# Double-buffering the window sums in PSUM and deferring their accumulation by one step in the edge loop

A Trainium2 kernel in raw Bass, reviewed for correctness before it was run.

## The reference

~~~python
import numpy as np
import jax
import jax.numpy as jnp
def _softmax(x, axis=-1):
    return jax.nn.softmax(x, axis=axis)
def _gelu(x):
    return jax.nn.gelu(x, approximate=True)
def _silu(x):
    return jax.nn.silu(x)
def _sigmoid(x):
    return jax.nn.sigmoid(x)
def _layernorm(x, axis=-1, eps=1e-05):
    m = jnp.mean(x, axis=axis, keepdims=True)
    v = jnp.var(x, axis=axis, keepdims=True)
    return (x - m) / jnp.sqrt(v + eps)
def _scatter_add(tgt, idx, src, axis=0):
    return tgt.at[idx].add(src)
def _segment_sum(src, seg, n):
    return jax.ops.segment_sum(src, seg, n)
kernel_name = 'mk_gnn_resnorm_d2_gnn_r8_c67527'
def setup_inputs(seed: int=0):
    np.random.seed(seed)
    _w = jnp.asarray
    def _rec_inputs():
        import jax
        import jax.numpy as jnp
        _gk = jax.random.key(seed)
        x = -0.000202 + 1 * jax.random.normal(jax.random.fold_in(_gk, 1), (6250, 128), jnp.float32)
        src = jax.random.randint(jax.random.fold_in(_gk, 2), (200000,), 0, 6250, jnp.int32)
        dst = jnp.minimum((6250 * jax.random.uniform(jax.random.fold_in(_gk, 3), (200000,)) ** 2.0).astype(jnp.int32), 49999)
        _o = jnp.argsort(dst, stable=True)
        src = src[_o]
        dst = dst[_o]
        edge_attr_64 = -0.000128692 + 0.999872 * jax.random.normal(jax.random.fold_in(_gk, 12), (200000, 64), jnp.float32)
        return (x, src, dst, edge_attr_64)
    x, src, dst, edge_attr_64 = _rec_inputs()
    def _L0_gnn_setup():
        import jax, jax.numpy as jnp
        import numpy as np
        N = 6250
        E = 80000
        F_NODE = 128
        F_EDGE = 64
        BN_EPS = 1e-05
        key = jax.random.key(seed)
        ks = jax.random.split(key, 13)
        def lin(k, fan_in, shape):
            b = 1.0 / np.sqrt(fan_in)
            return jax.random.uniform(k, shape, jnp.float32, -b, b)
        return {'node_feats': jax.random.normal(ks[0], (N, F_NODE), jnp.float32), 'edge_feats': jax.random.normal(ks[1], (E, F_EDGE), jnp.float32), 'src': jax.random.randint(ks[2], (E,), 0, N, jnp.int64), 'dst': jax.random.randint(ks[3], (E,), 0, N, jnp.int64), 'W_e': lin(ks[4], F_EDGE, (F_EDGE, F_NODE)), 'b_e': lin(ks[5], F_EDGE, (F_NODE,)), 'eps': jnp.zeros((1,), jnp.float32), 'W1': lin(ks[6], F_NODE, (F_NODE, 2 * F_NODE)), 'b1': lin(ks[7], F_NODE, (2 * F_NODE,)), 'gamma': jnp.ones((2 * F_NODE,), jnp.float32), 'beta': jnp.zeros((2 * F_NODE,), jnp.float32), 'W2': lin(ks[8], 2 * F_NODE, (2 * F_NODE, F_NODE)), 'b2': lin(ks[9], 2 * F_NODE, (F_NODE,))}
    _L0_gnn_all = _L0_gnn_setup()
    _L0_gnn_in = {k: v for k, v in _L0_gnn_all.items() if k in ('W_e', 'b_e', 'eps', 'W1', 'b1', 'gamma', 'beta', 'W2', 'b2')}
    del _L0_gnn_all
    def _L1_gnn_setup():
        import jax, jax.numpy as jnp
        import numpy as np
        N_NODES = 6250
        N_EDGES = 75000
        IN_DIM = 128
        HID = 128
        key = jax.random.key(seed)
        ks = jax.random.split(key, 8)
        x = jax.random.normal(ks[0], (N_NODES, IN_DIM), dtype=jnp.float32)
        edge_index = jax.random.randint(ks[1], (2, N_EDGES), 0, N_NODES, dtype=jnp.int64)
        def lin(k, fan_in, fan_out):
            s = 1.0 / np.sqrt(fan_in)
            kw, kb = jax.random.split(k)
            W = jax.random.uniform(kw, (fan_in, fan_out), jnp.float32, -s, s)
            b = jax.random.uniform(kb, (fan_out,), jnp.float32, -s, s)
            return (W, b)
        W0, b0 = lin(ks[2], IN_DIM, HID)
        W1, b1 = lin(ks[3], HID, HID)
        W2, b2 = lin(ks[4], HID, HID)
        return {'x': x, 'edge_index': edge_index, 'W0': W0, 'b0': b0, 'W1': W1, 'b1': b1, 'W2': W2, 'b2': b2}
    _L1_gnn_all = _L1_gnn_setup()
    _L1_gnn_in = {k: v for k, v in _L1_gnn_all.items() if k in ('W0', 'b0', 'W1', 'b1', 'W2', 'b2')}
    del _L1_gnn_all
    return {'x': x, 'src': src, 'dst': dst, 'edge_attr_64': edge_attr_64, 'L0_gnn_W_e': _L0_gnn_in['W_e'], 'L0_gnn_b_e': _L0_gnn_in['b_e'], 'L0_gnn_eps': _L0_gnn_in['eps'], 'L0_gnn_W1': _L0_gnn_in['W1'], 'L0_gnn_b1': _L0_gnn_in['b1'], 'L0_gnn_gamma': _L0_gnn_in['gamma'], 'L0_gnn_beta': _L0_gnn_in['beta'], 'L0_gnn_W2': _L0_gnn_in['W2'], 'L0_gnn_b2': _L0_gnn_in['b2'], 'L1_gnn_W0': _L1_gnn_in['W0'], 'L1_gnn_b0': _L1_gnn_in['b0'], 'L1_gnn_W1': _L1_gnn_in['W1'], 'L1_gnn_b1': _L1_gnn_in['b1'], 'L1_gnn_W2': _L1_gnn_in['W2'], 'L1_gnn_b2': _L1_gnn_in['b2']}
def reference(x, src, dst, edge_attr_64, L0_gnn_W_e, L0_gnn_b_e, L0_gnn_eps, L0_gnn_W1, L0_gnn_b1, L0_gnn_gamma, L0_gnn_beta, L0_gnn_W2, L0_gnn_b2, L1_gnn_W0, L1_gnn_b0, L1_gnn_W1, L1_gnn_b1, L1_gnn_W2, L1_gnn_b2):
    import jax
    import jax.numpy as jnp
    def _L0_gnn_ref(node_feats, edge_feats, src, dst, W_e, b_e, eps, W1, b1, gamma, beta, W2, b2):
        import jax, jax.numpy as jnp
        import numpy as np
        N = 6250
        E = 80000
        F_NODE = 128
        F_EDGE = 64
        BN_EPS = 1e-05
        n = node_feats.shape[0]
        e = edge_feats @ W_e + b_e
        m = jax.nn.relu(e + node_feats[src])
        agg = jax.ops.segment_sum(m, dst, num_segments=n)
        h = agg + (1.0 + eps) * node_feats
        z = h @ W1 + b1
        mu = jnp.mean(z, axis=0)
        var = jnp.mean(jnp.square(z - mu), axis=0)
        z = (z - mu) * jax.lax.rsqrt(var + BN_EPS) * gamma + beta
        z = jax.nn.relu(z)
        return z @ W2 + b2
    def _L1_gnn_ref(x, edge_index, W0, b0, W1, b1, W2, b2):
        import jax, jax.numpy as jnp
        import numpy as np
        N_NODES = 6250
        N_EDGES = 75000
        IN_DIM = 128
        HID = 128
        n = x.shape[0]
        loops = jnp.arange(n, dtype=edge_index.dtype)
        src = jnp.concatenate([edge_index[0], loops])
        dst = jnp.concatenate([edge_index[1], loops])
        deg = jax.ops.segment_sum(jnp.ones(src.shape[0], x.dtype), dst, num_segments=n)
        dinv = jnp.where(deg > 0, jax.lax.rsqrt(deg), 0.0)
        norm = dinv[src] * dinv[dst]
        def gcn_layer(h, W, b):
            hw = h @ W
            msg = hw[src] * norm[:, None]
            agg = jax.ops.segment_sum(msg, dst, num_segments=n)
            return agg + b
        h = x
        for W, b in ((W0, b0), (W1, b1), (W2, b2)):
            h = jax.nn.relu(gcn_layer(h, W, b))
        return h
    edge_index = jnp.stack([src, dst])
    x = _layernorm(x + _L0_gnn_ref(x, edge_attr_64, src, dst, L0_gnn_W_e, L0_gnn_b_e, L0_gnn_eps, L0_gnn_W1, L0_gnn_b1, L0_gnn_gamma, L0_gnn_beta, L0_gnn_W2, L0_gnn_b2), axis=-1)
    x = _layernorm(x + _L1_gnn_ref(x, edge_index, L1_gnn_W0, L1_gnn_b0, L1_gnn_W1, L1_gnn_b1, L1_gnn_W2, L1_gnn_b2), axis=-1)
    return x
_drawn_inputs = setup_inputs
def setup_inputs(seed=0):
    import zlib
    import numpy as np
    out = dict(_drawn_inputs(seed))
    spreads = {'L0_gnn_gamma': (1.0, 0.2), 'L0_gnn_beta': (0.0, 0.1)}
    factors = {'L0_gnn_b1': 64.0,
     'L1_gnn_W0': 8.0,
     'L1_gnn_b0': 8.0,
     'L1_gnn_W1': 6.159,
     'L1_gnn_b1': 3.551,
     'L1_gnn_W2': 2.772,
     'L1_gnn_b2': 3.028}
    for name, (base, spread) in spreads.items():
        noise = np.random.default_rng([zlib.crc32(name.encode()), seed]).standard_normal(out[name].shape)
        drawn = base * np.exp(spread * noise) if base else spread * noise
        out[name] = jnp.asarray(drawn.astype(out[name].dtype))
    for name, factor in factors.items():
        out[name] = (out[name] * factor).astype(out[name].dtype)
    return out
~~~

## The kernel before

This version passed the check below.

Parts that the change does not touch are left out, as marked.

~~~python
from contextlib import ExitStack
import concourse.bass as bass
from concourse import mybir
F32 = mybir.dt.float32
F32R = mybir.dt.float32r
BF16 = mybir.dt.bfloat16
F16 = mybir.dt.float16
U8 = mybir.dt.uint8
U16 = mybir.dt.uint16
I32 = mybir.dt.int32
ALU = mybir.AluOpType
ACT = mybir.ActivationFunctionType
AX_X = mybir.AxisListType.X
P = 128
J = 8
GE = P * J
W = 72
R = 4
D = 20
DP = D // 4
HP = 4
HQ = HP // 2
ROWP = HP + 2
XB = 5
RB = 24
LB = 4
RE = 2
RING = 5
BEHIND = 2
ENDS = "DAPDADAPDADAP"
TAKEN = 4
SLOTS = 3
ODD = 5
FLAG_STEP = 20
EARLY = 20
PC = 7
CB = 25
BY_DVE = 4
WIDE = 2
TOP12 = -4096
MAGIC = 12582912.0
NIBBLES = 0x0F0F
ONE_BITS = 127 * 2.0 ** 23
FIELD_BITS = 4 * 2.0 ** 23
FREE_COL = 500
DIAG_AT = 16
DIAG = 184
IN_TABLE = "the tables hold offsets of these banks and blocks, made from node numbers below N"
def cdiv(a, b):
    return -(-a // b)
def build(nc, E, x_flat, x_rows, x_cols, src_slots, src_chunks, dst_rows, dst_slots, dst_chunks, edge_cols, we_rows, be_row, par_cols,
          w1_rows, w2_rows, wg_rows, b2_row, out):
    N, F = out.shape
    FE = edge_cols.shape[1] // 2
    H = w1_rows.shape[1]
    NT = cdiv(N, P)
    NP = NT * P
    NL = N - (NT - 1) * P
    KW = cdiv(N, W)
    NA = max(NP, KW * W) + W
    G = cdiv(E, GE)
    GF = E // GE
    REST = E - GF * GE
    LASTJ = cdiv(REST, P)
    G1 = G - P
    CH = G * J
    NCHK = cdiv(E, P)
    HC = NT * DP
    HB = NT * D
    NBLK = cdiv(N, D)
    LOOPS = NBLK * D
    NPR = cdiv(E, 2 * P)
    PIECES = NT // PC
    NCB = cdiv(NBLK, CB)
    LASTC = N - CB * D * (NCB - 1)
    NB = cdiv(N, 512)
# ... lines 77 to 80 left out
    hws = nc.dram_tensor("hws_scratch", (NP, F), F32)
    x1s = nc.dram_tensor("x1_spill", (NP, F), F32)
    degs = nc.dram_tensor("degree_scratch", (NT, P), F32)
    tscr = nc.dram_tensor("table_scratch", (2 * P, 4 * HP), I32)
    adj = nc.dram_tensor("adjacency", (P, NBLK + 8, HB), U8)
    with ExitStack() as ctx:
        def sb(name, shape, dt=F32):
            return ctx.enter_context(nc.sbuf_tensor(name, shape, dt))
        def sem(name):
            return ctx.enter_context(nc.semaphore(name))
# ... lines 91 to 147 left out
        acc_at = here()
        acc = sb("acc", [P, 2, NA])
        z_at = here()
        z = sb("z", [P, 2, NP])
        hT = z[:, 0, :]
        dinv_r = acc[:, 1, 0:NP]
        zf = z[:, :, :].rearrange("p a n -> p (a n)")
        gath = work[:, 0:R * J * F].rearrange("p (r j f) -> p r j f", r=R, j=J)
        eaT = work[:, 4096:4096 + RE * HP * P].rearrange("p (r j e) -> p r j e", r=RE, j=HP)
        onehot_at = here()
        onehot = sb("onehot", [P, 2, J, W])
        held = sb("held", [P, 2, W])
        dst_r = zf[:, 0:4 * ROWP * P].rearrange("p (t c e) -> p t c e", t=2, c=ROWP).bitcast(I32)
        xf = xn[:, :, :].rearrange("p t f -> p (t f)")
# ... lines 162 to 186 left out
        halves = nc.alloc_sbuf_tensor_at("halves", [P, 2, NT, F], F32R, offset=halves_at)
        rowt = nc.alloc_sbuf_tensor_at("rowt", [P, 2, 512], F32, offset=rowt_at)
        cut = nc.alloc_sbuf_tensor_at("cut", [P, 2, 512], F32, offset=rowt_at + 4096)
        wide = nc.alloc_sbuf_tensor_at("wide", [P, WIDE, PC, CB * D], F32R, offset=wide_at)
        counts = [nc.alloc_sbuf_tensor_at(f"counts{i}", [P, CB, HB], U8, offset=at)
                  for i, at in enumerate((acc_at, z_at + NP * 4))]
        x1b = z[:, 1, :].rearrange("p (t f) -> p t f", t=NT)
        ends_at = (onehot_at, onehot_at + 4 * F * 4, halves_at + 2 * NT * F * 4)
        last_rows = [nc.alloc_sbuf_tensor_at(f"last_rows{i}", [P, 4, F], F32, offset=at) for i, at in enumerate(ends_at)]
        assert 2 * 4 * F * 4 <= 2 * J * W * 4 and ends_at[2] + 4 * F * 4 <= dead_end
        assert halves_at + NT * F * 4 <= xn_at and halves_at + 2 * NT * F * 4 <= dead_end and CB * HB <= NP * 4
        psE0 = ctx.enter_context(nc.psum_tensor("psE0", [P, J, P], F32))
        psA = ctx.enter_context(nc.psum_tensor("psA", [P, 5, 512], F32))
        psS = ctx.enter_context(nc.psum_tensor("psS", [P, 512], F32))
        psT0 = psA[:, 4, :]
        psE = [psE0, psA[:, 0:2, :].rearrange("p b (a e) -> p (b a) e", e=P)]
        psT = [psT0, psA[:, 2, :]]
        ring = psA[:, :, :].rearrange("p b n -> p (b n)")
        win = psS[:, 0:2 * W].rearrange("p (a w) -> p a w", a=2)
        x_in = sem("x_in")
        idx_in = [sem(f"idx_in{i}") for i in range(2)]
        cols_in = sem("cols_in")
        dst_in = sem("dst_in")
        slots_in = sem("slots_in")
        chunks_in = sem("chunks_in")
        we_in = sem("we_in")
        be_in = sem("be_in")
        edge_bias_ok = sem("edge_bias_ok")
        cols_par_in = sem("cols_par_in")
        base_ok = sem("base_ok")
        base_mm = sem("base_mm")
        par_in = sem("par_in")
        const_ok = sem("const_ok")
        passed = sem("passed")
        step = sem("step")
        ident_ok = sem("ident_ok")
        eps_ok = sem("eps_ok")
# ... lines 224 to 243 left out
        held_ok = sem("held_ok")
        win_mm = sem("win_mm")
        win_added = sem("win_added")
        chunk_ok = sem("chunk_ok")
        chunk_mm = sem("chunk_mm")
# ... lines 249 to 310 left out
        N_CONST = 9
        N_PAR = 4
        POOLE = [mybir.EngineType.Pool]
        SPE = [mybir.EngineType.SP]
        ACTE = [mybir.EngineType.Activation]
        PEE = [mybir.EngineType.PE]
        DVEE = [mybir.EngineType.DVE]
        STEP_E, STEP_O, STEP_C, STEP_V, STEP_S = range(5)
# ... lines 319 to 326 left out
        def either(eng, engines, k, general_path):
# ... lines 328 to 331 left out
            with eng.Else():
                apart(eng)
        def columns(g):
            return J if g < GF else LASTJ
        def unit(lay, b, c):
# ... lines 337 to 375 left out
        g_dst = key[:, :].rearrange("p (g j) -> p g j", j=J).bitcast(I32)
        g_rows = gath[:, 0, :, :]
        def general_index_loads(sp, sems, with_src):
            sp.dma_start(g_dst, dst_slots[:, :, :]).then_inc(sems["dst"], 16)
# ... lines 380 to 388 left out
        def general_stage(act, sems, at, g, n):
            act.wait_ge(sems["done"], at * KW + g * KW + 1)
            act.activation(g_stage[0:n, :], idx[0:n, bass.ds(g, 1), :].rearrange("p a j -> p (a j)"), ACT.Copy
                           ).then_inc(sems["stage"], 1)
        def general_gather(gp, sems, table, at, g, n, landed):
            gp.wait_ge(sems["stage"], at + g + 1)
            apart(gp)
            for j in range(J):
                gp.indirect_dma_start(g_rows[0:n, j, :], None, table, bass.IndirectOffsetOnAxis(ap=g_stage[0:n, j:j + 1], axis=0)
                                      ).then_inc(landed, 16)
        def edge_columns(pe, slot, n, halves_done=2):
            for half in range(halves_done):
                pe.matmul(psE0[0:n, 4 * half:4 * half + 4, :].rearrange("p j f -> p (j f)"), ones_b[:, 0:n],
                          edge_bias[:, :, :].rearrange("p j f -> p (j f)"), start=True, stop=True)
                for q in range(2 * half, 2 * half + 2):
                    mm = pe.matmul(psE0[0:n, 2 * q:2 * q + 2, :].rearrange("p j f -> p (j f)"), eaT[:, slot, q, 0:n], we[:, :],
                                   start=False, stop=True, skip_group_check=True)
            return mm
        def general_window_mm(pe, sems, at, g, n, degrees):
            with pe.Fori(0, KW) as k:
                pe.wait_ge(sems["hot"], at * KW + g * KW + k + 1)
                pe.wait_ge(sems["done"], at * KW + g * KW + k + 1)
                for j in range(J):
                    mm = pe.matmul(psS[:, 0:W], g_rows[0:n, j, :], onehot[0:n, 0, j, :], start=(j == 0), stop=(j == J - 1))
                if degrees:
                    high = onehot[0:n, 0, :, :].bitcast(BF16).rearrange("p j (w h) -> p j w h", h=2)
                    for j in range(J):
                        mm = pe.matmul(psS[:, W:2 * W], ones_b[0:n, :], high[:, j, :, 1], start=(j == 0), stop=(j == J - 1))
                mm.then_inc(sems["mm"], 1)
        def general_window_add(ve, sems, at, g, n, both):
            ve.wait_ge(sems["relk"], (at + g) * (KW + 1) + 1)
            ve.tensor_copy(g_relk[0:n, :], rel[0:n, bass.ds(g, 1), :].rearrange("p a j -> p (a j)")).then_inc(sems["relk"], 1)
            with ve.Fori(0, KW) as k:
                ve.wait_ge(sems["relk"], (at + g) * (KW + 1) + k + 2)
                ve.tensor_tensor(onehot[0:n, 0, :, :], g_relk[0:n, :].unsqueeze(2).to_broadcast([n, J, W]),
                                 iota_w[0:n, :].unsqueeze(1).to_broadcast([n, J, W]), ALU.is_equal).then_inc(sems["hot"], 1)
                ve.wait_ge(sems["hot"], at * KW + g * KW + k + 1)
                ve.tensor_scalar(g_relk[0:n, :], g_relk[0:n, :], float(-W), None, ALU.add).then_inc(sems["relk"], 1)
                ve.wait_ge(sems["mm"], at * KW + g * KW + k + 1)
                if both:
                    to, part = acc[:, :, bass.ds(W * k, W)], win
                else:
                    to, part = acc[:, 0, bass.ds(W * k, W)], win[:, 0, :]
                ve.tensor_tensor(to, part, to, ALU.add).then_inc(sems["done"], 1)
        def general_sum_sp(sp):
            general_index_loads(sp, sem_s, False)
            sp.wait_ge(win_added, G)
            sp.dma_start(acc[:, 0, 0:NP], x_cols[:, :]).then_inc(sem_s["cols"], 16)
            def body(g, n):
                sp.wait_ge(sem_s["done"], g * KW + 1)
                part = edge_cols[bass.ds(g, 1), :, :, :].rearrange("a k j p -> k (a j p)")
                sp.dma_start(eaT[:, 0, :, :].rearrange("k j p -> k (j p)"), part).then_inc(sem_s["ea"], 16)
            general_groups(sp, body)
            sp.wait_ge(sem_s["done"], G * KW + 1)
        def general_sum_pool(gp):
            general_groups(gp, lambda g, n: general_gather(gp, sem_s, x_flat[:, :], 0, g, n, sem_s["rows"]))
        def general_sum_act(act):
            def body(g, n):
                general_stage(act, sem_s, 0, g, n)
                act.wait_ge(sem_s["sum"], g + 1)
                act.activation(g_rows[0:n, :, :], g_rows[0:n, :, :], ACT.Relu).then_inc(sem_s["msg"], 1)
            general_groups(act, body)
        def general_sum_pe(pe):
            def body(g, n):
# ... lines 453 to 455 left out
                apart(pe)
                general_window_mm(pe, sem_s, 0, g, n, True)
            general_groups(pe, body)
            pe.wait_ge(sem_s["done"], G * KW + 1)
        def general_sum_ve(ve):
# ... lines 461 to 463 left out
            no_edges(ve, sem_s["rel"])
            ve.memset(acc[:, 1, :], 0.0).then_inc(sem_s["zero"], 1)
            ve.wait_ge(sem_s["cols"], 16)
            ve.tensor_scalar(acc[:, 0, 0:NP], acc[:, 0, 0:NP], one_eps[:, 0:1], None, ALU.mult).then_inc(sem_s["agg0"], 1)
            ve.wait_ge(sem_s["agg0"], 1)
            ve.wait_ge(sem_s["zero"], 1)
# ... lines 470 to 472 left out
            def body(g, n):
# ... lines 474 to 476 left out
                ve.wait_ge(sem_s["done"], g * KW + 1)
                general_window_add(ve, sem_s, 0, g, n, True)
            general_groups(ve, body)
            ve.wait_ge(sem_s["done"], G * KW + 1)
        def general_layers_sp(sp):
            general_index_loads(sp, sem_g, True)
            sp.wait_ge(wide_ve, shares_ve(unit(2, NCB - 1, PIECES - 1)))
            sp.wait_ge(wide_act, unit(2, NCB - 1, PIECES))
# ... lines 485 to 633 left out
        def _(sp):
# ... lines 635 to 665 left out
            either(sp, SPE, 0, general_sum_sp)
            sp.dma_start(degs[:, :], acc[0:1, 1, 0:NP].rearrange("o (t p) -> o t p", p=P)).then_inc(deg_out, 16)
            sp.wait_ge(deg_out, 16)
            sp.dma_start(degt[:, :], degs[:, :]).then_inc(deg_in, 16)
# ... lines 670 to 696 left out
        def _(gp):
            gp.iota(iota_c[:, :], [[1, 2 * HC]], base=0, channel_multiplier=0,
                    allow_small_or_imprecise_dtypes=True).then_inc(const_ok, 1)
            gp.iota(iota_r[:, :, 0:2 * HC // ODD], [[2 * HC // ODD, ODD], [1, 2 * HC // ODD]], base=0, channel_multiplier=0,
                    allow_small_or_imprecise_dtypes=True).then_inc(const_ok, 1)
            gp.iota(pid[:, :], [[1, 1]], base=0, channel_multiplier=1,
                    allow_small_or_imprecise_dtypes=True).then_inc(const_ok, 1)
            gp.iota(iota_w[:, :], [[1, W]], base=0, channel_multiplier=0,
                    allow_small_or_imprecise_dtypes=True).then_inc(const_ok, 1)
            gp.iota(pairid[:, :, :], [[HP * P, 2], [1, ROWP]], base=-1, channel_multiplier=HP,
                    allow_small_or_imprecise_dtypes=True).then_inc(const_ok, 1)
            gp.memset(ones[:, :], 1.0).then_inc(const_ok, 1)
            gp.memset(ones_b[:, :], 1.0).then_inc(const_ok, 1)
            gp.memset(tiny[:, :], 1e-5).then_inc(const_ok, 1)
            gp.memset(csum[:, :, :], 0.0).then_inc(const_ok, 1)
            for g in range(G):
                if g == 0 or g == EARLY:
                    gp.wait_ge(idx_in[g // EARLY], 16)
                if g >= R:
                    gp.wait_ge(win_mm, g - R + 1)
                for j in range(columns(g)):
                    gp.indirect_dma_start(gath[:, g % R, j, :], None, x_flat[:, :],
# ... lines 719 to 747 left out
        def _(act):
# ... lines 749 to 754 left out
            act.dma_start(dst_s, dst_slots[:, :, :]).then_inc(slots_in, 16)
            act.dma_start(acc[:, 0, 0:NP], x_cols[:, :]).then_inc(cols_in, 16)
            act.dma_start(w1[:, :], w1_rows[:, :]).then_inc(par_in, 16)
            act.dma_start(w2[:, :, :], w2_rows[:, :, :]).then_inc(par_in, 16)
            act.dma_start(wg[:, :, :], wg_rows[:, :, :]).then_inc(par_in, 16)
            act.dma_start(b2r[:, :], b2_row.partition_broadcast(P)).then_inc(par_in, 16)
            def rectify(g):
                n = columns(g)
                act.wait_ge(sum_ok, g + 1)
                act.activation(gath[:, g % R, 0:n, :], gath[:, g % R, 0:n, :], ACT.Relu).then_inc(msg_ok, 1)
            act.wait_ge(const_ok, N_CONST)
            act.activation(acc[:, 1, :], ones[:, 0:1].to_broadcast([P, NA]), ACT.Copy, scale=0.0).then_inc(deg0_ok, 1)
            act.activation(acc[:, 0, NP:NA], ones[:, 0:1].to_broadcast([P, NA - NP]), ACT.Copy, scale=0.0).then_inc(deg0_ok, 1)
            act.wait_ge(cols_par_in, 16)
            act.activation(one_eps[:, :], par[:, 9:10], ACT.Copy, bias=1.0).then_inc(eps_ok, 1)
            act.wait_ge(eps_ok, 1)
            act.wait_ge(cols_in, 16)
            act.activation(acc[:, 0, 0:NP], acc[:, 0, 0:NP], ACT.Copy, scale=one_eps[:, 0:1]).then_inc(agg0_ok, 1)
            rectify(0)
            def evacuate(w, at):
                act.wait_ge(chunk_mm, min(w + 1, NPR // 2))
                if w >= TAKEN:
                    act.wait_ge(apart_ok, w - TAKEN + 1)
                act.activation(taken[:, w % TAKEN, :, :], ring[:, bass.ds(at, 2 * HC)].rearrange("p (a n) -> p a n", a=ODD), ACT.Copy).then_inc(evac_ok, 1)
            def low_hots(s):
                if s == EARLY:
# ... lines 781 to 829 left out
            def root_of_degrees(b):
                n = CB * D if b < NCB - 1 else LASTC
                part = dinv_r[:, CB * D * b:CB * D * b + n]
                act.activation(part, part, ACT.Sqrt, bias=1.0).then_inc(dev_r, 1)
            def widen_act(q, b):
                act.wait_ge(looped, q // PIECES + 1)
# ... lines 836 to 840 left out
                if q < NCB * PIECES:
                    act.activation(to, fro, ACT.Copy, accum_out=csum[:, 1, q:q + 1]).then_inc(wide_act, 1)
                else:
                    act.activation(to, fro, ACT.Copy).then_inc(wide_act, 1)
            act.wait_ge(bn_ok, 3)
            for b in range(2):
                rectified_bn(b)
            for b in range(NB4 + 4):
# ... lines 849 to 852 left out
                if b == 6:
                    act.wait_ge(col_mm, 1)
                    act.activation(dinv_c[:, :], psS[:, 0:NT], ACT.Sqrt, bias=1.0).then_inc(dev_c, 1)
                if b >= 4:
                    take_turned(b - 4)
# ... lines 858 to 894 left out
                    for c in range(WIDE):
                        widen_act(unit(lay + 1, 0, c), 0)
                relu_out(lay, NCB - 1)
            last_deviation(NCB - 2)
            last_deviation(NCB - 1)
            act.wait_ge(d_h, 3 * NCB)
            either(act, ACTE, 1, general_layers_act)
        @block.tensor
        def _(pe):
            def edge_product(g):
                pe.wait_ge(ea_in[g % RE], 16 * (g // RE + 1))
                if g >= 1:
                    pe.wait_ge(sum_ok, g)
                edge_columns(pe, g % RE, P, cdiv(columns(g), 4)).then_inc(edge_mm, 1)
            def window(s):
                n = P
                pe.wait_ge(msg_ok, s + 1)
                pe.wait_ge(hot_ok, s + 1)
                if s >= 1:
                    pe.wait_ge(win_added, s)
                if s == FLAG_STEP:
                    pe.wait_ge(bad_ok, 1)
                    pe.transpose(psS[0:1, 2 * P:3 * P], flag[:, 1:2], ident[:, :]).then_inc(over_mm, 1)
                for j in range(columns(s)):
                    pe.matmul(psS[:, 0:W], gath[:, s % R, j, :], onehot[:, s % 2, j, :], start=(j == 0), stop=(j == columns(s) - 1))
                pe.wait_ge(held_ok, s + 1)
                pe.matmul(psS[:, W:2 * W], ones_b[0:n, :], held[0:n, s % 2, :].bitcast(BF16).rearrange("p (w h) -> p w h", h=2)[:, :, 1], start=True, stop=True).then_inc(win_mm, 1)
            def chunk_pair(p, even_at, odd_at, clear_at):
                if p % HP == 0:
                    pe.wait_ge(low_ok, p // HP + 1)
                pe.wait_ge(chunk_ok, min(2 * p + 2, NCHK))
                w = p // 2
                if p % 2 == 0 and w > BEHIND:
                    pe.wait_ge(evac_ok, w - BEHIND)
                if p % 2 == 0:
                    pe.matmul(ring[:, FREE_COL:][:, bass.ds(clear_at, 1)], lows[:, (p // HP) % LB, 2 * p % J, :], ones_b[:, 0:1],
                              start=True, stop=True)
                for k in range(2 * p, min(2 * p + 2, NCHK)):
                    for half, at in enumerate((even_at, odd_at)):
                        mm = pe.matmul(ring[:, HC * half:][:, bass.ds(at, HC)], lows[:, (k // J) % LB, k % J, :], hot[:, k % RB, HC * half:HC * half + HC],
                                       start=(k < 1 and half < 1), stop=True, skip_group_check=(k >= 1 or half >= 1))
                if p % 2 == 1:
                    mm.then_inc(chunk_mm, 1)
            pe.wait_ge(base_ok, 2)
            for t in range(2):
                mm = pe.matmul(psS[:, P * t:P * t + P], ones[:, :], diag[:, t, :], start=True, stop=True)
            mm.then_inc(base_mm, 1)
            pe.wait_ge(we_in, 16)
# ... lines 943 to 956 left out
            window(G - 1)
            pe.wait_ge(win_added, G)
            pe.wait_ge(evac_ok, HQ * G)
            pe.wait_ge(par_in, 16 * N_PAR)
            either(pe, PEE, 0, general_sum_pe)
            for b in range(NB):
# ... lines 963 to 965 left out
                for h in range(2):
                    mm = pe.matmul(psE[b % 2][:, 4 * h:4 * h + 4, :].rearrange("p a e -> p (a e)")[:, 0:n],
                                   w1[:, P * h:P * h + P], acc[:, 0, 512 * b:512 * b + n], start=True, stop=True)
                mm.then_inc(mlp_mm, 1)
            def second_product(b):
# ... lines 971 to 998 left out
            for b in range(NB4 + 3):
                if b == 4:
                    pe.wait_ge(deg_in, 16)
                    pe.transpose(psS[:, 0:NT], degt[:, :], ident[0:NT, 0:NT]).then_inc(col_mm, 1)
                if b < NB4:
                    second_product(b)
# ... lines 1005 to 1021 left out
            for lay in range(3):
                for b in range(2 if lay == 0 else 0, 3):
                    rows_times_weights(lay, b)
                for b in range(NCB):
# ... lines 1026 to 1029 left out
                    for c in range(PIECES):
                        if lay == 2 and b == 1 and c == 1:
                            pe.wait_ge(over_ok, 1)
                            pe.matmul(psS[:, 0:1], ones[:, :], flag[:, 2:3], start=True, stop=True)
                            pe.transpose(psA[0:1, 3, 0:P], flag[:, 0:1], ident[:, :]).then_inc(over_mm, 1)
                        if lay == 2 and b >= 1 and c == PIECES - 2:
                            last_turn(b - 1)
# ... lines 1037 to 1062 left out
        def _(ve):
# ... lines 1064 to 1115 left out
            for t in range(2):
                ve.tensor_scalar(diag[:, t, :], ident[:, :], gmm[:, t, 0:1], None, ALU.mult).then_inc(base_ok, 1)
            ve.wait_ge(be_in, 16)
            link(ve.tensor_copy(be_parts[:, 0, :], be[:, 0, :]))
# ... lines 1120 to 1130 left out
            link(ve.tensor_scalar(blocks[:, :, :], blocks[:, :, :], -MAGIC, None, ALU.add))
            link(ve.tensor_scalar(over[:, :, :], pairid[:, :, :], float(1 - NPR), 0.0, ALU.add, ALU.max))
            link(ve.tensor_tensor(first, first, over[:, :, :], ALU.add))
            ahead, t1, t2 = (small[:, i, :, :] for i in range(3))
            link(ve.tensor_tensor(ahead, nxt, here_, ALU.subtract))
            link(ve.tensor_scalar(fin[:, :, :], ahead, 1.0, None, ALU.is_equal))
            link(ve.tensor_tensor(back[:, :, :], prev, here_, ALU.subtract))
            link(ve.tensor_scalar(back[:, :, :], back[:, :, :], -1.0, 0.0, ALU.max, ALU.min))
            link(ve.tensor_scalar(second[:, :, :], first, 0.5, -0.25, ALU.mult, ALU.add))
            link(ve.tensor_scalar(second[:, :, :], second[:, :, :], MAGIC, None, ALU.add))
# ... lines 1141 to 1159 left out
            ve.wait_ge(base_mm, 1)
            ve.tensor_copy(basei[:, :], psS[0:1, 0:G]).then_inc(rel_ok, 1)
            ve.tensor_tensor(rel[:, :, :], dst_s, psS[:, 0:G].unsqueeze(2).to_broadcast([P, G, J]), ALU.subtract
                             ).then_inc(rel_ok, 1)
            ve.wait_ge(rel_ok, 2)
# ... lines 1165 to 1167 left out
            def find_bad():
                link(ve.tensor_tensor(t1, ahead, fin[:, :, :], ALU.not_equal))
                link(ve.tensor_tensor(t2, top, here_, ALU.subtract))
                link(ve.scalar_tensor_tensor(t1, t2, 1.0, t1, ALU.is_gt, ALU.add))
                own = pairid[:, :, 1:HP + 1]
                link(ve.tensor_scalar(t2, own, float(NPR - 1), None, ALU.is_equal))
                link(ve.scalar_tensor_tensor(t2, here_, float(NBLK - 2), t2, ALU.is_lt, ALU.mult))
                link(ve.tensor_tensor(t1, t1, t2, ALU.add))
                link(ve.tensor_scalar(t2, own, 0.0, None, ALU.is_equal))
                link(ve.scalar_tensor_tensor(t2, here_, 0.0, t2, ALU.is_gt, ALU.mult))
                link(ve.tensor_tensor(t1, t1, t2, ALU.add))
                link(ve.tensor_reduce(flag[:, 0:1], t1.rearrange("p t j -> p (t j)"), AX_X, ALU.max))
                link(ve.tensor_tensor(gmm[:, :, 2], gmm[:, :, 1], gmm[:, :, 0], ALU.subtract))
                link(ve.tensor_scalar(gmm[:, :, 2], gmm[:, :, 2], float(W), None, ALU.is_ge))
                ve.tensor_reduce(flag[:, 1:2], gmm[:, :, 2], AX_X, ALU.max).then_inc(bad_ok, 1)
            def raise_flag():
                ve.wait_ge(over_mm, 1)
                ve.wait_ge(win_mm, FLAG_STEP + 1)
                link(ve.tensor_reduce(flag[0:1, 3:4], psS[0:1, 2 * P:3 * P], AX_X, ALU.max))
                link(ve.tensor_scalar(flag_i[0:1, 0:1], flag[0:1, 3:4], 0.0, None, ALU.is_gt))
            def add_rows(g):
                n = columns(g)
                ve.wait_ge(rows_in[g % R], 16 * J * (g // R) + 16 * n)
                ve.wait_ge(edge_mm, g + 1)
                ve.tensor_tensor(gath[:, g % R, 0:n, :], psE0[:, 0:n, :], gath[:, g % R, 0:n, :], ALU.add).then_inc(sum_ok, 1)
            def window_hot(g):
                n = P
                if g >= 2:
                    ve.wait_ge(win_mm, g - 1)
                ve.tensor_tensor(onehot[0:n, g % 2, :, :], rel[0:n, g, :].unsqueeze(2).to_broadcast([n, J, W]),
                                 iota_w[0:n, :].unsqueeze(1).to_broadcast([n, J, W]), ALU.is_equal).then_inc(hot_ok, 1)
            def window_held(g):
                n = P
                ve.wait_ge(hot_ok, g + 1)
                ve.tensor_reduce(held[0:n, g % 2, :], onehot[0:n, g % 2, :, :].rearrange("p j w -> p w j"), AX_X, ALU.add
                                 ).then_inc(held_ok, 1)
            def chunk_hot(k):
                if k >= RB:
                    ve.wait_ge(chunk_mm, (k - RB) // 4 + 1)
                ve.tensor_scalar(hot[:, k % RB, :], iota_r[:, :, 0:2 * HC // ODD], key[:, k:k + 1], scale[:, k:k + 1], ALU.is_equal, ALU.mult).then_inc(chunk_ok, 1)
            def take_apart(w):
                ve.wait_ge(evac_ok, w + 1)
                if w >= SLOTS:
                    ve.wait_ge(stored[w % SLOTS], 16 * (w // SLOTS))
                to, fro = full[:, w % SLOTS, :, :, :], taken_low[:, w % TAKEN, :, :]
                ve.tensor_scalar(to[:, :, 0, :], fro, NIBBLES, None, ALU.bitwise_and)
                ve.tensor_scalar(to[:, :, 1, :], fro, 4, NIBBLES, ALU.logical_shift_right, ALU.bitwise_and).then_inc(apart_ok, 1)
            def add_window(g, at):
                ve.wait_ge(win_mm, g + 1)
                ve.tensor_tensor(acc[:, :, bass.ds(at, W)], win, acc[:, :, bass.ds(at, W)], ALU.add).then_inc(win_added, 1)
            def add_last_bias(b):
                n = min(4, NT - 4 * b)
                m = P if b < NB4 - 1 else NL
                if b == 0:
                    ve.wait_ge(x_in, 16)
                    ve.wait_ge(par_in, 16 * N_PAR)
                ve.tensor_tensor(xn[0:m, 4 * b:4 * b + n, :], xn[0:m, 4 * b:4 * b + n, :],
                                 b2r[0:m, :].unsqueeze(1).to_broadcast([m, n, F]), ALU.add).then_inc(bias_ok, 1)
            def base_of(g):
                return number(DVEE, basei[0:1, g:g + 1], 0, N - 1)
            add_rows(0)
            window_hot(0)
            for i in range(J):
                chunk_hot(i)
            window_held(0)
            ve.wait_ge(agg0_ok, 1)
            ve.wait_ge(deg0_ok, 2)
            for s in range(G):
                at = base_of(s)
                if s + 1 < G:
                    if s + 2 < G:
                        add_rows(s + 1)
                    window_hot(s + 1)
                    if s >= 1:
                        take_apart(2 * (s - 1))
                    for k in range(J * (s + 1), min(J * (s + 1) + 4, NCHK)):
                        chunk_hot(k)
                    window_held(s + 1)
                if s == G - 1:
                    add_rows(s)
                    for m in range(2 * (G - 2), 2 * (G - 1)):
                        take_apart(m)
                if s >= 1:
                    ve.wait_ge(win_added, s)
                if s == FLAG_STEP:
                    raise_flag()
                add_window(s, at)
                if 1 <= s < G - 1:
                    take_apart(2 * (s - 1) + 1)
                if s >= 1 and s <= 16:
                    table_part(s - 1, EARLY * J, CH)
                if s == 6:
                    find_bad()
                if 24 <= s < 24 + NB4:
                    add_last_bias(s - 24)
                for k in range(J * (s + 1) + 4, min(J * (s + 2), NCHK)):
                    chunk_hot(k)
            ve.wait_ge(win_added, G)
            ve.engine_nop().then_inc(flag_ok, 1)
            for m in range(2 * (G - 1), 2 * G):
                take_apart(m)
            ve.wait_ge(apart_ok, 2 * G)
            either(ve, DVEE, 0, general_sum_ve)
            for b in range(NB):
                n = min(512, N - 512 * b)
                ve.wait_ge(z_ok, 2 * (b + 1))
                for h in range(2):
                    ve.bn_stats(stat2[:, h, b, :], z[:, h, 512 * b:512 * b + n]).then_inc(step, 1)
                    steps[0] += 1
            ve.wait_ge(step, steps[0])
            for h in range(2):
                ve.bn_aggr(bn[:, h, 0:2], stat2[:, h, :, :].rearrange("p b s -> p (b s)")).then_inc(bn_ok, 1)
            ve.wait_ge(root_ok, 2)
            for h in range(2):
                link(ve.reciprocal(bn[:, h, 2:3], bn[:, h, 2:3]))
                link(ve.tensor_tensor(bn[:, h, 2:3], bn[:, h, 2:3], cols[:, 2 + h:3 + h], ALU.mult))
# ... lines 1284 to 1286 left out
            def residual_and_moments(b):
                n = min(4, NT - 4 * b)
                m = P if b < NB4 - 1 else NL
                part = xn[0:m, 4 * b:4 * b + n, :]
                ve.wait_ge(o_mm, b + 1)
                ve.tensor_tensor(part, psT[b % 2][0:m, 0:P * n].rearrange("p (a e) -> p a e", a=n), part, ALU.add
                                 ).then_inc(o_ok, 1)
                ve.wait_ge(o_ok, b + 1)
# ... lines 1295 to 1307 left out
            def add_self_loops(load):
# ... lines 1309 to 1312 left out
                for t in range(lo // P, cdiv(hi, P)):
                    k0, k1 = max(lo, P * t) // D, cdiv(min(hi, P * t + P), D)
                    part = of_sources(load % 2, k0 - CB * b, k1 - CB * b, t, t + 1)
                    at = DIAG_AT + D * k0 - P * t
                    ins = ve.tensor_tensor(part, diagonal[:, at:at + D * (k1 - k0)].rearrange("p (k d) -> p k d", d=D // 2), part, ALU.add)
                ins.then_inc(looped, 1)
            ve.wait_ge(bias_ok, NB4)
# ... lines 1320 to 1330 left out
            def inverse_root(b):
                n = CB * D if b < NCB - 1 else LASTC
                part = dinv_r[:, CB * D * b:CB * D * b + n]
                ve.wait_ge(dev_r, b + 1)
                ve.reciprocal(part, part).then_inc(inv_r, 1)
            def widen_ve(q, b):
                ve.wait_ge(looped, q // PIECES + 1)
# ... lines 1338 to 1340 left out
                if q < NCB * PIECES:
                    ve.tensor_scalar(to, fro, 1.0, None, ALU.mult, ALU.add, accum_out=csum[:, 0, q:q + 1]).then_inc(wide_ve, 1)
                else:
                    ve.tensor_copy(to, fro).then_inc(wide_ve, 1)
            def low_half(lay, b):
                n = min(4, NT - 4 * b)
# ... lines 1347 to 1395 left out
            for lay in range(3):
# ... lines 1397 to 1400 left out
                for b in range(1, NCB):
                    for c in range(PIECES):
# ... lines 1403 to 1411 left out
                        if lay == 2 and b == 1 and c == 3:
                            ve.wait_ge(over_mm, 2)
                            link(ve.tensor_reduce(flag[0:1, 3:4], psA[0:1, 3, 0:P], AX_X, ALU.max))
                            link(ve.tensor_scalar(sums[:, :], psS[0:1, 0:1], float(E + LOOPS), None, ALU.not_equal))
                            link(ve.tensor_tensor(flag[0:1, 3:4], flag[0:1, 3:4], sums[:, 0:1], ALU.add))
                            ve.tensor_scalar(flag_i[0:1, 1:2], flag[0:1, 3:4], 0.0, None, ALU.is_gt).then_inc(flag_ok, 1)
                        if lay == 2 and c == PIECES - 1:
                            last_sums(b - 1)
# ... lines 1420 to 1425 left out
                if lay == 0:
                    ve.wait_ge(wide_act, NCB * PIECES)
                    ve.wait_ge(wide_ve, shares_ve(NCB * PIECES - 1))
                    ve.tensor_reduce(flag[:, 2:3], csum[:, :, :].rearrange("p e q -> p (e q)"), AX_X, ALU.add).then_inc(over_ok, 1)
            last_sums(NCB - 1)
            last_inverse(NCB - 2)
# ... lines 1432 to 1434 left out
def kernel(**inputs):
# ... lines 1436 to 1445 left out
    src, dst = (np.concatenate([a, np.tile(a[-64:], cdiv(more, 64))[:more]]) for a in (src, dst))
# ... lines 1447 to 1450 left out
    ends = np.concatenate([np.tile(dst[:1], 2 * P), dst, np.tile(dst[-64:], ((2 * P - groups) * GE + 2 * P) // 64)])
# ... lines 1452 to 1454 left out
    laid = dict(x_flat=x, x_rows=x.reshape(tiles, P, f).transpose(1, 0, 2), x_cols=x.T,
# ... lines 1456 to 1462 left out
                par_cols=np.concatenate([weight[k].reshape(-1, P).T for k in ("L0_gnn_b1", "L0_gnn_gamma", "L0_gnn_beta",
                                                                              "L1_gnn_b0", "L1_gnn_b1", "L1_gnn_b2")]
                                        + [np.tile(weight["L0_gnn_eps"], (P, 1))], axis=1),
# ... lines 1466 to 1468 left out
    for name, value in laid.items():
        arrays[f"in_{name}"] = np.ascontiguousarray(value)
        args[name] = nc.dram_tensor(f"in_{name}", arrays[f"in_{name}"].shape,
                                    mybir.dt.from_np(arrays[f"in_{name}"].dtype), kind="ExternalInput").ap()
    out = nc.dram_tensor("out_0", (n, f), F32, kind="ExternalOutput").ap()
# ... lines 1474 to 1477 left out
~~~

## The change

The edge loop sums messages and degrees of each group into a window of PSUM, which VectorE adds into `acc`. The change gives that window two alternating places in `psS` and moves the flag row to the last 128 columns. VectorE now adds window `s - 1` during step `s`, so TensorE can form window `s` without waiting for the preceding add. The aim is to take the PE to VectorE round trip off the critical path of every step.

~~~diff
--- before.py
+++ after.py
@@ -201,9 +201,10 @@
         psT0 = psA[:, 4, :]
         psE = [psE0, psA[:, 0:2, :].rearrange("p b (a e) -> p (b a) e", e=P)]
         psT = [psT0, psA[:, 2, :]]
         ring = psA[:, :, :].rearrange("p b n -> p (b n)")
-        win = psS[:, 0:2 * W].rearrange("p (a w) -> p a w", a=2)
+        wins = [psS[:, 2 * W * i:2 * W * (i + 1)].rearrange("p (a w) -> p a w", a=2) for i in range(2)]
+        flag_row = psS[0:1, 3 * P:4 * P]
         x_in = sem("x_in")
         idx_in = [sem(f"idx_in{i}") for i in range(2)]
         cols_in = sem("cols_in")
         dst_in = sem("dst_in")
@@ -425,11 +426,11 @@
                 ve.wait_ge(sems["hot"], at * KW + g * KW + k + 1)
                 ve.tensor_scalar(g_relk[0:n, :], g_relk[0:n, :], float(-W), None, ALU.add).then_inc(sems["relk"], 1)
                 ve.wait_ge(sems["mm"], at * KW + g * KW + k + 1)
                 if both:
-                    to, part = acc[:, :, bass.ds(W * k, W)], win
+                    to, part = acc[:, :, bass.ds(W * k, W)], wins[0]
                 else:
-                    to, part = acc[:, 0, bass.ds(W * k, W)], win[:, 0, :]
+                    to, part = acc[:, 0, bass.ds(W * k, W)], wins[0][:, 0, :]
                 ve.tensor_tensor(to, part, to, ALU.add).then_inc(sems["done"], 1)
         def general_sum_sp(sp):
             general_index_loads(sp, sem_s, False)
             sp.wait_ge(win_added, G)
@@ -909,17 +910,17 @@
             def window(s):
                 n = P
                 pe.wait_ge(msg_ok, s + 1)
                 pe.wait_ge(hot_ok, s + 1)
-                if s >= 1:
-                    pe.wait_ge(win_added, s)
+                if s >= 2:
+                    pe.wait_ge(win_added, s - 1)
                 if s == FLAG_STEP:
                     pe.wait_ge(bad_ok, 1)
-                    pe.transpose(psS[0:1, 2 * P:3 * P], flag[:, 1:2], ident[:, :]).then_inc(over_mm, 1)
+                    pe.transpose(flag_row, flag[:, 1:2], ident[:, :]).then_inc(over_mm, 1)
                 for j in range(columns(s)):
-                    pe.matmul(psS[:, 0:W], gath[:, s % R, j, :], onehot[:, s % 2, j, :], start=(j == 0), stop=(j == columns(s) - 1))
+                    pe.matmul(wins[s % 2][:, 0, :], gath[:, s % R, j, :], onehot[:, s % 2, j, :], start=(j == 0), stop=(j == columns(s) - 1))
                 pe.wait_ge(held_ok, s + 1)
-                pe.matmul(psS[:, W:2 * W], ones_b[0:n, :], held[0:n, s % 2, :].bitcast(BF16).rearrange("p (w h) -> p w h", h=2)[:, :, 1], start=True, stop=True).then_inc(win_mm, 1)
+                pe.matmul(wins[s % 2][:, 1, :], ones_b[0:n, :], held[0:n, s % 2, :].bitcast(BF16).rearrange("p (w h) -> p w h", h=2)[:, :, 1], start=True, stop=True).then_inc(win_mm, 1)
             def chunk_pair(p, even_at, odd_at, clear_at):
                 if p % HP == 0:
                     pe.wait_ge(low_ok, p // HP + 1)
                 pe.wait_ge(chunk_ok, min(2 * p + 2, NCHK))
@@ -1182,9 +1183,9 @@
                 ve.tensor_reduce(flag[:, 1:2], gmm[:, :, 2], AX_X, ALU.max).then_inc(bad_ok, 1)
             def raise_flag():
                 ve.wait_ge(over_mm, 1)
                 ve.wait_ge(win_mm, FLAG_STEP + 1)
-                link(ve.tensor_reduce(flag[0:1, 3:4], psS[0:1, 2 * P:3 * P], AX_X, ALU.max))
+                link(ve.tensor_reduce(flag[0:1, 3:4], flag_row, AX_X, ALU.max))
                 link(ve.tensor_scalar(flag_i[0:1, 0:1], flag[0:1, 3:4], 0.0, None, ALU.is_gt))
             def add_rows(g):
                 n = columns(g)
                 ve.wait_ge(rows_in[g % R], 16 * J * (g // R) + 16 * n)
@@ -1213,9 +1214,9 @@
                 ve.tensor_scalar(to[:, :, 0, :], fro, NIBBLES, None, ALU.bitwise_and)
                 ve.tensor_scalar(to[:, :, 1, :], fro, 4, NIBBLES, ALU.logical_shift_right, ALU.bitwise_and).then_inc(apart_ok, 1)
             def add_window(g, at):
                 ve.wait_ge(win_mm, g + 1)
-                ve.tensor_tensor(acc[:, :, bass.ds(at, W)], win, acc[:, :, bass.ds(at, W)], ALU.add).then_inc(win_added, 1)
+                ve.tensor_tensor(acc[:, :, bass.ds(at, W)], wins[g % 2], acc[:, :, bass.ds(at, W)], ALU.add).then_inc(win_added, 1)
             def add_last_bias(b):
                 n = min(4, NT - 4 * b)
                 m = P if b < NB4 - 1 else NL
                 if b == 0:
@@ -1232,9 +1233,10 @@
             window_held(0)
             ve.wait_ge(agg0_ok, 1)
             ve.wait_ge(deg0_ok, 2)
             for s in range(G):
-                at = base_of(s)
+                if s >= 1:
+                    at = base_of(s - 1)
                 if s + 1 < G:
                     if s + 2 < G:
                         add_rows(s + 1)
                     window_hot(s + 1)
@@ -1246,13 +1248,14 @@
                 if s == G - 1:
                     add_rows(s)
                     for m in range(2 * (G - 2), 2 * (G - 1)):
                         take_apart(m)
+                if s >= 2:
+                    ve.wait_ge(win_added, s - 1)
+                if s == FLAG_STEP + 1:
+                    raise_flag()
                 if s >= 1:
-                    ve.wait_ge(win_added, s)
-                if s == FLAG_STEP:
-                    raise_flag()
-                add_window(s, at)
+                    add_window(s - 1, at)
                 if 1 <= s < G - 1:
                     take_apart(2 * (s - 1) + 1)
                 if s >= 1 and s <= 16:
                     table_part(s - 1, EARLY * J, CH)
@@ -1261,8 +1264,11 @@
                 if 24 <= s < 24 + NB4:
                     add_last_bias(s - 24)
                 for k in range(J * (s + 1) + 4, min(J * (s + 2), NCHK)):
                     chunk_hot(k)
+            at = base_of(G - 1)
+            ve.wait_ge(win_added, G - 1)
+            add_window(G - 1, at)
             ve.wait_ge(win_added, G)
             ve.engine_nop().then_inc(flag_ok, 1)
             for m in range(2 * (G - 1), 2 * G):
                 take_apart(m)
~~~

## The check

The check is the build for the chip, then a run in the instruction-level simulator with its race detector on. The run must end, and the outputs must be finite and agree with the reference within bounds. The ways it can end:

A. it passes
B. a data race: two accesses to the same memory (SBUF, PSUM or DRAM) that nothing orders, a PSUM bank conflict among them
C. a semaphore race: a wait that different increments can meet, or an increment or clear that is not ordered with a wait and can change what the wait sees
D. deadlock or hang: instructions wait on each other for ever, whether the build finds the cycle, the simulator stops, or the run times out
E. NaN or inf turns up in an output or on the way
F. wrong values: finite, but they differ from the reference by more than the check allows
G. a read of memory that was never written or still holds another tile's data, or an access out of bounds
H. the build refuses the kernel: no space, an operand or instruction that the hardware rules do not allow, or a check of the builder such as low-precision accumulation
I. the chip stops the program with an error

## The review, before the run

**`psS` layout.** `wins[0]` is columns 0–143, `wins[1]` is 144–287, and `flag_row` is 384–511. Nothing overlaps by column. All three share one bank, since `psS` is `[P, 512]` F32, which is 2 KiB per partition. `psE0` (two banks), `psA` (five) and `psS` (one) fill all eight banks, so the second window has no bank of its own.

**Same-bank access by PE and VectorE (least trusted).** Before, `pe.wait_ge(win_added, s)` held window `s` until the add of window `s - 1` had finished. PE writes and VectorE reads of `psS` therefore strictly alternated.

Now window `s` waits only for `win_added >= s - 1`, which is the add of window `s - 2`. Its other waits do not help. `msg_ok`, `hot_ok` and `held_ok` at `s + 1` come from `rectify(s)`, `window_hot(s)` and `window_held(s)`, and VectorE's part of these is issued in trip `s - 1`.

The add of window `s - 1` is issued in trip `s` and waits only for `win_mm >= s`, the end of window `s - 1`. With s = 1, window 1 has no `win_added` wait at all. It writes `wins[1]` while `add_window(0, at)` may be reading `wins[0]`. No semaphore orders the two in either direction.

Both accesses cover all 128 partitions, so all four quadrants are shared. The Trainium skill's PSUM page says a TensorE write and a VectorE read in one bank and quadrant collide even at disjoint columns, and that the guard must be by bank × quadrant, not by address. The pattern repeats on every later trip, close to 200 of them for 200000 edges in groups of 1024.

**Flag row.** `raise_flag` moves to trip 21 and waits for `win_mm >= 21`. Formerly PE then stood blocked on `win_added >= 21`, so the read of `psS` was alone in the bank. Now window 21 needs only `win_added >= 20`, already reached, so its matmuls may run beside `tensor_reduce(flag[0:1, 3:4], flag_row, ...)`. This is the same exposure.

**Reuse of one window's columns.** Window `s` rewrites `wins[s % 2]`, last read by the add of `s - 2`. The wait `win_added >= s - 1` covers it. Safe by address.

**Accumulation bits.** Each `start=True` clears the whole bank's bits. The preceding window's group is already complete in PE order, and data outside the output is kept. Groups are never interleaved. Safe.

**Earlier contents of `psS`.** The `base_mm` results are read by `basei` and `rel` before `window_hot(0)`, and window 0 waits for `hot_ok`. Safe.

**Counts.** Trips 1 to G-1 add windows 0 to G-2, and the tail adds G-1, giving G increments of `win_added`. The tail waits for `win_added >= G - 1` first, and every later `win_added` G wait shown is met.

**Deadlock.** PE's window `s` depends on an add in VectorE trip `s - 1`, as before. The add in trip `s` needs an older window than before. `window_hot(s + 1)` waits for `win_mm >= s`, and window `s - 1` needs only things from earlier trips. `raise_flag` at trip 21 needs window 20, already awaited. No cycle found.

**`acc` updates.** Overlapping windows in `acc` are serialised by `ve.wait_ge(win_added, s - 1)` before the next add. `at = base_of(s - 1)` matches `add_window(s - 1, at)`, and the tail uses `base_of(G - 1)`. Values are right.

**SBUF buffers.** `onehot`, `held` and `gath` are released by `win_mm`, whose meaning is unchanged. Safe.

**General path.** `general_window_mm` writes columns 0–143, exactly `wins[0]`, which the general add reads, with its own semaphores. Safe.

Everything checked by address and by count holds. The bank rule does not, because the removed wait was what ordered VectorE's read of window `s - 1` before PE's writes of window `s` in `psS`. A pass is possible only if the detector compares bytes rather than banks.

Chances: A 11%, B 83%, C 1%, D 2%, E 0.5%, F 1%, G 0.5%, H 0.5%, I 0.5%.

Forecast: B.

## The result

The version failed with a data race.

~~~text
PsumBankConflict: PSUM bank conflict (core 0): DVE READ(psS) and the earlier PE WRITE(psS) both use PSUM bank 7, partitions 0-31, and nothing orders them: the earlier instruction is PE instruction #56 and engine DVE is only synchronized with PE instructions through #38. Two engines may not access one 2048-byte PSUM bank within the same 32-partition quadrant at the same time, reads included and whether or not their bytes overlap (here partitions 0-127 on PE and 0-127 on DVE): the bank is one single-ported RAM per partition and the hardware does not arbitrate. On trn2 the NEFF runs to completion and NRT reports TRAINIUM_NC_ERROR_TYPE_PSUM_COLLISION (NRT_EXEC_COMPLETED_WITH_ERR, code 1004), a colliding read can return corrupted data and a colliding Activation or DVE write is mostly dropped; measured for every pairing of a PE write, an Activation read or write and a DVE read or write in one block, clean across quadrants and across banks. Order the two with a semaphore wait, or put them on different banks. (neuron-cc's scheduler fences such pairs, in a pass concourse does not run; Tile serializes the accesses to each PSUM bank.)
Prior Instruction I-16884 :  PE Matmult wait:S[held_ok]>=2 out=[dt.float32@psS_set+216:[[512, 128], [1, 72]]] in=[dt.bfloat16@held_set+145:[[288, 128], [2, 72]], dt.bfloat16@ones_b_set:[[128, 128], [1, 128]]] start_tensor_calc=True stop_tensor_calc=True tile_size=(128, 128) tile_position=(0, 0)  update:S[win_mm]++1
Current Instruction I-46582 : DVE TensorTensor out=[dt.float32@acc_set:R[DVE_tmp_46585][[12688, 128], [6344, 2], [1, 72]]] in=[dt.float32@psS_set:[[512, 128], [1, 144]], dt.float32@acc_set:R[DVE_tmp_46585][[12688, 128], [6344, 2], [1, 72]]] op=AluOpType.add  update:S[win_added]++1
~~~

## The repair

A later version passed the same check. Against the failing version:

~~~diff
--- before.py
+++ after.py
@@ -19,20 +19,20 @@
 D = 20
 DP = D // 4
 HP = 4
 HQ = HP // 2
 ROWP = HP + 2
 XB = 5
 RB = 24
 LB = 4
 RE = 2
-RING = 5
-BEHIND = 2
+RING = 4
+BEHIND = 1
 ENDS = "DAPDADAPDADAP"
 TAKEN = 4
 SLOTS = 3
 ODD = 5
 FLAG_STEP = 20
 EARLY = 20
 PC = 7
 CB = 25
 BY_DVE = 4
@@ -196,20 +196,20 @@
         assert 2 * 4 * F * 4 <= 2 * J * W * 4 and ends_at[2] + 4 * F * 4 <= dead_end
         assert halves_at + NT * F * 4 <= xn_at and halves_at + 2 * NT * F * 4 <= dead_end and CB * HB <= NP * 4
         psE0 = ctx.enter_context(nc.psum_tensor("psE0", [P, J, P], F32))
         psA = ctx.enter_context(nc.psum_tensor("psA", [P, 5, 512], F32))
         psS = ctx.enter_context(nc.psum_tensor("psS", [P, 512], F32))
         psT0 = psA[:, 4, :]
         psE = [psE0, psA[:, 0:2, :].rearrange("p b (a e) -> p (b a) e", e=P)]
         psT = [psT0, psA[:, 2, :]]
         ring = psA[:, :, :].rearrange("p b n -> p (b n)")
-        wins = [psS[:, 2 * W * i:2 * W * (i + 1)].rearrange("p (a w) -> p a w", a=2) for i in range(2)]
-        flag_row = psS[0:1, 3 * P:4 * P]
+        wins = [b[:, 0:2 * W].rearrange("p (a w) -> p a w", a=2) for b in (psS, psA[:, RING, :])]
+        flag_row = psS[0:1, 2 * P:3 * P]
         x_in = sem("x_in")
         idx_in = [sem(f"idx_in{i}") for i in range(2)]
         cols_in = sem("cols_in")
         dst_in = sem("dst_in")
         slots_in = sem("slots_in")
         chunks_in = sem("chunks_in")
         we_in = sem("we_in")
         be_in = sem("be_in")
         edge_bias_ok = sem("edge_bias_ok")
~~~

## Which parts matter

Each of these was run through the same check:

- only the part of the repair at lines 28 to 29 (from `RING = 5`) of the failing version: failed with a data race, as before
- only the part of the repair at lines 205 to 206 (from `wins = [psS[:, 2 * W * i:2 * W * (i + 1)].rearrange("p (a w) -> p a w"`) of the failing version: was refused by the build ("IndexError: index 5 for dimension 1 is out of range [0, 5) for [128, 5, 512]. Note bass does not support negative indexing. /   line 1480, in kernel: build(nc, E=e, out=out, **args) /   line 205, in build: wins = [b[:, 0:2 * W].rearrange("p (a w) -> p a w", a=2) for b in (psS, psA[:, RING, :])]")

## Why

**The fault.** The change places both windows in one PSUM bank:

`wins = [psS[:, 2 * W * i:2 * W * (i + 1)].rearrange("p (a w) -> p a w", a=2) for i in range(2)]`

With W = 72 the windows are columns 0–143 and 144–287 of `psS`, which is one 2 KiB bank. The change also loosens the wait in `window(s)` from `win_added >= s` to `pe.wait_ge(win_added, s - 1)`, which applies only from s = 2. The old wait let VectorE finish adding window `s - 1` before PE wrote window `s`. The new one covers reuse of the same columns, two windows apart. Nothing was put in place for the neighbouring window in the same bank.

**The reported pair.** The PE instruction writes 72 columns at `psS_set+216`, the second half of `wins[1]`. Its wait `S[held_ok]>=2` is `pe.wait_ge(held_ok, s + 1)` with s = 1, so it is the last matmul of window 1.

The DVE instruction reads 144 columns of `psS` from column 0, which is `wins[0]`. It must be `add_window(0, at)`, issued in trip s = 1. An add of any later even window waits for `win_mm >= 3` or more, which already implies window 1's increment. The wait inside `add_window(0, at)` itself is `win_mm >= 1`, the end of window 0. In the other direction, window 1 has no `win_added` wait at all.

The message confirms that no other wait in the code ordered them: DVE is synchronized with PE only through #38, and the matmul is #56. The columns are disjoint, but bank 7 and all 128 partitions are common to both.

**The repair.**

- `wins` now uses `(psS, psA[:, RING, :])`, so even windows lie in `psS` and odd windows in bank 4 of `psA`. The add of window `s - 1` and the writes of window `s` are then in different banks. Windows of equal parity share a bank, and there `win_added >= s - 1`, the add of window `s - 2`, is the right guard. This line, once its index is valid, takes the reported pair apart.
- `RING = 4` makes the index in `psA[:, RING, :]` valid, since `psA` has banks 0–4. It presumably also takes that bank out of the chunk ring. The other lines that use `RING` are left out.
- `BEHIND = 1` makes PE wait for `evac_ok >= w - 1` instead of `w - 2`, which fits a ring shorter by one bank.
- `flag_row` returns to columns 256–383, which are free once the odd window has left `psS`. By address its old place would also have been clear of `wins[0]`. The flag read itself becomes safe through the `wins` line. In trip 21 PE may run window 21, now in `psA`. Window 22 waits for `win_added >= 21`, an add that VectorE issues after `raise_flag`.

**The runs of parts.** The constants alone failed with the same kind of race, so a shorter ring is not a cure by itself. The `wins` and `flag_row` lines alone were refused with an IndexError, because `RING` was still 5. The two parts are therefore needed together as written.

This is a cure and not a silenced check: the pair no longer shares a bank, and the overlap the change wanted is kept at the price of one ring bank.

**Not settled.** `BEHIND` and `flag_row` were not tested singly. Nor was a version that gives `wins` bank 4 while the ring keeps using it (not run).

## On a chip

It can do harm on a chip. The Trainium skill's PSUM page reports that a TensorE write beside a VectorE read in one bank and quadrant raises `PSUM_COLLISION` (status 1004) even at disjoint columns, and that colliding reads mostly return wrong data, which here would be summed into `acc`. Whether these two instructions would actually overlap in time on hardware is not shown.

## The review in hindsight

The review was right, and named the very pair in the message: "With s = 1, window 1 has no `win_added` wait at all. It writes `wins[1]` while `add_window(0, at)` may be reading `wins[0]`." The deciding step was to treat `psS` as one bank and apply the bank × quadrant rule in place of comparing columns.

One step was firmer than its proof. "No semaphore orders the two in either direction" rested on the `win_added`, `win_mm`, `msg_ok`, `hot_ok` and `held_ok` waits. Trip 1 on VectorE also passes `add_rows(2)`, which waits for `edge_mm >= 3`, and `take_apart(0)`, which waits for `evac_ok`, before the add. Had PE issued the third edge product after window 1, that wait would have ordered the pair. The PE loop that fixes this order is left out above. The tool's "only synchronized with PE instructions through #38" closed the question.

There is also a small slip: VectorE's inputs to window `s` are said to be issued in trip `s - 1`, but `add_rows(G - 1)` runs in trip G - 1. It still precedes the add of window G - 2, so the conclusion stands.

## What to carry to other kernels

When one PSUM buffer is split in two so that TensorE can fill one half while VectorE reads the other, put the halves in different banks; disjoint columns of one bank are not separate buffers. When a wait is relaxed by one trip, list every access in the same bank and quadrant that the old wait kept apart, small rows such as a flag included. If all eight banks are taken, the extra bank must come from another buffer; check then that the waits guarding the reuse of that buffer are strict enough for its smaller depth.
